# A change to a kernel

A Trainium2 kernel in raw Bass. Each change is traced through the code before it is run; then its result is given, and at the end why.

## The inputs

From the reference program:

~~~python
kernel_name = 'mk_conv_attn_hybrid_d4_conv_nchw128_r2_2f8d71'
~~~

The reference program's inputs, by name, type and shape:

~~~text
x: float32 [8, 64, 32, 32]
L0_conv_w_off: float32 [18, 64, 3, 3]
L0_conv_b_off: float32 [18]
L0_conv_w_main: float32 [64, 64, 3, 3]
L0_conv_b_main: float32 [64]
L1_conv_W_in: float32 [64, 256]
L1_conv_conv_w: float32 [128, 2]
L1_conv_conv_b: float32 [128]
L1_conv_W_x: float32 [128, 36]
L1_conv_W_dt: float32 [4, 128]
L1_conv_b_dt: float32 [128]
L1_conv_A_log: float32 [128, 16]
L1_conv_D: float32 [128]
L1_conv_W_out: float32 [128, 64]
L1_conv_gn_gamma: float32 [64]
L1_conv_gn_beta: float32 [64]
L2_attn_Wq: float32 [64, 64]
L2_attn_bq: float32 [64]
L2_attn_Wk: float32 [64, 64]
L2_attn_bk: float32 [64]
L2_attn_Wv: float32 [64, 64]
L2_attn_bv: float32 [64]
L2_ffn_sigma: float32 [16]
L2_ffn_phi: float32 [2048, 16]
L2_ffn_M_u: float32 [4, 3, 64, 64]
L2_ffn_M_phi_plus: float32 [4, 16, 64, 64]
L2_ffn_M_phi_minus: float32 [4, 16, 64, 64]
L2_ffn_log_weights: float32 [4]
L2_ffn_gumbel: float32 [4]
L3_attn_Wq: float32 [64, 64]
L3_attn_Wk: float32 [64, 64]
L3_attn_Wv: float32 [64, 64]
L3_ffn_router_w: float32 [64, 8]
L3_ffn_router_b: float32 [8]
L3_ffn_expert_w: float32 [8, 64, 64]
L3_ffn_expert_b: float32 [8, 64]
~~~

## The kernel

This version passes the check below. Parts that the changes do not touch are left out, as marked.

~~~python
from contextlib import ExitStack
import numpy as np
import concourse.bass as bass
from concourse import mybir
F32 = mybir.dt.float32
BF16 = mybir.dt.bfloat16
I32 = mybir.dt.int32
U32 = mybir.dt.uint32
ALU = mybir.AluOpType
ACT = mybir.ActivationFunctionType
AX = mybir.AxisListType
P = 128
BATCH, C, H, W = 8, 64, 32, 32
L = H * W
PAIRS = BATCH // 2
BLK = L // P
TAPS = 9
KTILES = (TAPS + 1) // 2
# ... lines 19 to 23 left out
EXPERTS = 8
STU_EXPERTS = 4
HALF = L // 2
TOEP = HALF + 1
GROUPS = 2 * BLK
SLOTS = 4
NEG = -1.0e12
SCORE_SCALE = 1.0 / float(np.sqrt(L))
SEGMENTS = [(0, 64, 0), (64, 128, 1), (128, 256, 2), (256, 512, 3)]
# ... lines 33 to 39 stand in the diff
    def up(self, n=1):
        self.raised += n
        return self.sem, n
    def at(self, i, n):
        return self.sem, i * self.per_pair + (n + self.base)
def shape_constants():
    r = np.arange(P)
    ident = np.eye(P)
    mean_of = lambda g: (r[:, None] // g == r[None, :] // g) / g
    mask = np.where(r[None, :] > r[:, None], NEG / SCORE_SCALE, 0.0)
    tok = np.arange(L).reshape(BLK, P)
    lin = np.linspace(-1.0, 1.0, H).astype(np.float32)
    base = np.zeros((P, 2, BLK, 2, 3))
    base[:, :, :, 0, :] = lin[tok % W].T[:, None, :, None]
    base[:, :, :, 1, :] = lin[tok // W].T[:, None, :, None]
    rank = np.broadcast_to(np.arange(EXPERTS, 0, -1), (P, EXPERTS))
    pick = (r[:, None] % 32 == np.arange(32)[None, :]) * 1.0
    parts = [ident, mean_of(2), mean_of(16), mean_of(64), mask, base.reshape(P, -1), rank, pick]
    return np.ascontiguousarray(np.concatenate(parts, 1).astype(np.float32))
def hybrid_kernel(nc, x, consts, w_off, b_off, w_main, b_main, W_in, conv_w, conv_b, W_x, W_dt, b_dt,
# ... lines 60 to 63 left out
    with ctx:
        def sb(name, shape, dt=F32):
            return ctx.enter_context(nc.sbuf_tensor(name, shape, dt))
        signals = []
        def sig(name, per_pair=0, base=0):
            s = Signal(ctx.enter_context(nc.semaphore(name)), per_pair, base)
            signals.append((name, s))
            return s
        v, a, g, t = nc.vector, nc.scalar, nc.gpsimd, nc.tensor
        cst = sb("cst", [P, consts.shape[1]])
        ident, mean2, mean16, mean64, mask = (cst[:, P * n:P * n + P] for n in range(5))
        base = cst[:, 5 * P:5 * P + 96]
        rank = cst[:, 5 * P + 96:5 * P + 104]
        pick = cst[:, 5 * P + 104:5 * P + 136]
        woff = sb("woff", [P, 3, 96])
        wmain = sb("wmain", [P, KTILES, 2, P])
        win = sb("win", [P, 2, 4 * C])
        wxdt = sb("wxdt", [P, DT_RANK])
        wxbc = sb("wxbc", [P, 96])
        wdt = sb("wdt", [DT_RANK, P])
        wout = sb("wout", [P, 2, P])
        sel = sb("sel", [96, 32, P], BF16)
        negA = sb("negA", [P, N_STATE])
# ... lines 87 to 93 stand in the diff
        cols = sb("cols", [P, 12])
        (bmain, cw0, cw1, cb, bdt, dskip, gamma, beta, bq, bk, bv, eps) = (cols[:, n:n + 1] for n in range(12))
        mar = sb("mar", [P, 4, 3, P])
        mixw = sb("mixw", [P, 40])
        spow = sb("spow", [P, FILTERS])
        xin = sb("xin", [P, L])
        XF = sb("XF", [P, L])
        own_slots = sb("own_slots", [P, 2, TAPS * CORNERS * C])
        stream = sb("stream", [P, TAPS * CORNERS * C])
        samples = [sb(f"samples{n}", [P, TAPS, C]) for n in range(2)]
        coord = sb("coord", [P, 7, 96])
        wsplit = sb("wsplit", [P, GROUPS, 2, 3, 2])
        index = sb("index", [P, GROUPS, TAPS], U32)
        cweight = sb("cweight", [P, GROUPS, CORNERS, TAPS])
        sa = sb("sa", [P, 32])
        sbm = sb("sbm", [P, 32])
        sd = sb("sd", [P, 16])
        toep = [stream[:, 2 * TOEP * n:2 * TOEP * (n + 1)].rearrange("p (o m) -> p o m", o=2) for n in range(2)]
        lent = sb("lent", [P, 2 * L + 2 + 2 * 8 * P])
        XB = lent[:, 0:L]
        upad = lent[:, L:2 * L + 2]
# ... lines 115 to 120 stand in the diff
            return F[:, n, :]
# ... lines 122 to 128 stand in the diff
            def __init__(self, beside_b, ahead):
                wide_tiles = all_tiles[:, (19 if beside_b else ST) * L:]
                quarter = KTILES * HALF
# ... lines 132 to 135 left out
                self.offT = F[0:96, 15 if beside_b else 14, :]
                places = [own_slots[:, 0, :], own_slots[:, 1, :], stream[:]]
                if not beside_b:
                    places += [all_tiles[:, 13 * L:13 * L + TAPS * CORNERS * C]]
                self.slots = [w.rearrange("p (k n c) -> p k n c", k=TAPS, c=C) for w in places]
                self.ps_mean, self.ps_xnT, self.ps_offT, self.ps_offs = ps[0], ps[1], ps[0], ps[0]
                self.ahead = ahead
                if ahead:
# ... lines 144 to 147 left out
                    self.offT = F[0:96, 15, :]
# ... lines 149 to 154 left out
        in_attention, beside_b, in_scan = Places(False, False), Places(True, False), Places(False, True)
        def places(ja):
            return in_scan if not isinstance(ja, int) else beside_b if ja == 1 else in_attention
# ... lines 158 to 163 stand in the diff
        zeroed, loaded, tabled, mraw_in = sig("zeroed"), sig("loaded"), sig("tabled"), sig("mraw_in")
        boot_v, boot_a, ready, mspec_ok = sig("boot_v"), sig("boot_a"), sig("ready"), sig("mspec_ok")
        mixing_in, cleared, early, setup_done = sig("mixing_in"), sig("cleared"), sig("early"), sig("setup_done")
        RAW_LOADS = 7
        vA, vB, vC, vD = sig("vA", STEPS_A), sig("vB", STEPS_B), sig("vC", STEPS_C), sig("vD", STEPS_D)
# ... lines 169 to 174 left out
        pool_tick = sig("pool_tick", GROUPS, base=1)
        index_ok = sig("index_ok", 1)
        gathered = [sig(f"gathered{n}", 16 * TAPS * GROUPS // SLOTS) for n in range(SLOTS)]
        sample_ok = sig("sample_ok", GROUPS, base=1)
# ... lines 179 to 209 left out
        ld1 = LayerNorm("ld1", late, lambda j: upad, LN0, LN1, ps[0], ps[1])
        ld2 = LayerNorm("ld2", late, lambda j: upad, LN0, LN1, ps[2], ps[3])
# ... lines 212 to 218 left out
        conv_used = sig("conv_used", 4 * FILTERS, base=1)
        stu_ps = sig("stu_ps", 1)
        qkv_ps, qkv_ok = sig("qkv_ps", 3), sig("qkv_ok", 3)
# ... lines 222 to 231 stand in the diff
        out_v = out.rearrange("(i b) c h w -> i (b c) (h w)", b=2)
        col_of = lambda w: w.rearrange("(p a) -> p a", a=1)
        row_of = lambda w: w.rearrange("(a p) -> a p", a=1)
        bcast_row = lambda w: row_of(w).broadcast_to([P, w.shape[0]])
        image = [slice(0, C), slice(C, P)]
        groups = [(h, 4 * tq + b) for tq in range(2) for h in range(2) for b in range(4)]
        def run(eng, scan, attention):
# ... lines 239 to 242 left out
                attention(j - 1, j + 1)
            scan(PAIRS - 1, PAIRS - 2)
            scan(None, PAIRS - 1, PAIRS - 2)
# ... lines 246 to 252 stand in the diff
            gathers[-1] += [("turn", GROUPS - 1)]
            units = [("turn", m) for m in range(started - 1)]
            for q in range(GROUPS):
                units += [("query", q)] + (gathers.pop(0) if len(gathers) > 2 else []) + [("values", q)]
            units += [("router", 0)] + gathers.pop(0) + [("router", 1)] + [u for g in gathers for u in g] + [("router", 2)]
            return units + [("expert", m) for m in range(GROUPS)]
# ... lines 259 to 263 left out
        def gather_share(s):
            units = []
            for m in range(GROUPS):
# ... lines 267 to 277 left out
        def _(sp):
            def load(dst, src, s=loaded):
                sp.dma_start(dst, src).then_inc(*s.up(16))
# ... lines 281 to 294 left out
            for r in image:
                load(F[r, 8, 0:12 * C].rearrange("p (i r e) -> p i r e", i=4, e=C), M_u.rearrange("i r d e -> d i r e"), mraw_in)
            load(mixw[:, 0:4], bcast_row(log_weights), mraw_in)
            load(mixw[:, 4:8], bcast_row(gumbel), mraw_in)
            load(spow[:], bcast_row(sigma), mraw_in)
            assert mraw_in.raised == 16 * RAW_LOADS
            def load_rest():
                for h, r in enumerate(image):
                    for kk in range(KTILES):
                        for aa in range(2 if kk < KTILES - 1 else 1):
                            load(wmain[C * aa:C * aa + C, kk, h, r], w_main[2 * kk + aa])
                    load(win[r, h, :], W_in)
                    load(wout[:, h, r], W_out)
                    for n, w in enumerate((Wq2, Wk2, Wv2)):
                        load(wqkv2[r, n, r], w)
# ... lines 310 to 316 stand in the diff
                for dst, src in ((cb, conv_b), (bdt, b_dt), (dskip, D)):
                    load(dst, col_of(src))
                load(cols[:, 1:3], conv_w)
                load(wxdt[:], W_x[:, 0:DT_RANK])
                for q in range(3):
                    load(wxbc[:, 32 * q:32 * q + 32], W_x[:, DT_RANK:])
                load(wdt[:], W_dt)
                load(negA[:], A_log)
                load(brouter[:], bcast_row(router_b))
            def store_mixing():
                for e in range(STU_EXPERTS):
                    sg = 3 - e
                    sp.wait_ge(*mspec_ok.at(0, e + 1))
                    for odd in range(2):
                        load(mixing[:, :, 2 * sg + odd, :].rearrange("k d e -> d k e"),
# ... lines 332 to 425 left out
        def _(act):
# ... lines 427 to 451 left out
            def scan(jb, jc, jd=None, ja=None, jn=None):
# ... lines 453 to 459 left out
                def rows(h):
                    act.wait_ge(*xdbl_ps.at(jb, 2 * h + 1))
                    a.copy(bcs[h], ps[2][0:96, :]).then_inc(*bc_hi.up())
                    act.wait_ge(*xdbl_ps.at(jb, 2 * h + 2))
                    a.copy(F[0:DT_RANK, Y[h], :], ps[3][0:DT_RANK, :]).then_inc(*dtlow_ok.up())
# ... lines 465 to 470 left out
                if jb is not None and jc is None:
                    act.wait_ge(*x1_ok.at(jb, 2))
                    a.copy(XF[:], xin[:]).then_inc(*xcopy_ok.up())
# ... lines 474 to 496 left out
                if jb is not None:
                    step(1)
                    if jc is not None:
                        act.wait_ge(*lc2.x.at(jc, 1))
                        a.copy(XF[:], xin[:]).then_inc(*xcopy_ok.up())
# ... lines 502 to 510 left out
                if jc is not None:
                    act.wait_ge(*lc2.ok.at(jc, 1))
                    pad = cpad(jc)[:]
                    for c in range(2):
                        last = a.copy(F[:, RING, HALF * c:HALF * c + HALF].rearrange("p (j s) -> p j s", j=4),
                                      bass.AP(pad.tensor, pad.offset + 2 + c + 2 * (P - 1), [[pad.ap[0][0], P], [2 * P, 4], [-2, P]]))
                    last.then_inc(*urev_ok.up())
                    act.wait_ge(*uT_ps.at(jc, 1))
                    a.copy(f(UT), ps[1][:]).then_inc(*uT_ok.up())
                for s in range(NS):
# ... lines 521 to 528 left out
                    if jc is not None:
# ... lines 530 to 533 left out
                        a.copy(ring[m % 4], ps[1][:, 0:HALF]).then_inc(*conv_a.up())
# ... lines 535 to 551 left out
            def start(jd):
                for n in range(3):
                    act.wait_ge(*qkv_ps.at(jd, n + 1))
                    a.copy(f((Q, K, V)[n]), ps[2 + n % 2][:]).then_inc(*qkv_ok.up())
# ... lines 556 to 564 left out
            def chunk_copies(m, jd):
                for c, (j, b0, b1) in enumerate(chunks):
                    if j == m:
# ... lines 568 to 570 left out
                        a.copy(pts[c % 4][:, 0:P * (b1 - b0)], ps[2 + m % 2][:, HALF:HALF + P * (b1 - b0)]).then_inc(*pT_ok.up())
# ... lines 572 to 574 left out
            def copy_xnT(ja):
                act.wait_ge(*xnT_ps.at(ja, 1))
                a.copy(places(ja).xnT, places(ja).ps_xnT[:]).then_inc(*xnT_ok.up())
            def copy_offT(half, ja):
# ... lines 579 to 583 left out
                a.copy(offT[64:96, :, 0:W - 1], sums[64:96, :, 1:W]).then_inc(*offT_ok.up())
# ... lines 585 to 594 left out
            def samples_by_channel(m, ja):
# ... lines 596 to 600 left out
                a.copy(st[q % 2][:, 0:4, col:col + P], bank_t0.rearrange("p (k q) -> p k q", q=P)).then_inc(*sampleT.up())
                if m % 4 == 3:
                    a.copy(st[q % 2][0:C, 4, :], bank_t1[0:C, :]).then_inc(*sampleT4.up())
            def work(jd, ja, units):
                for unit, m in units:
                    if unit == "norm" and ja is not None:
                        rstd_A(ja)
                        copy_xnT(ja)
                    if unit == "offsets" and ja is not None:
                        copy_offT(m, ja)
                    if unit == "turn" and ja is not None:
                        samples_by_channel(m, ja)
                    if unit == "query" and jd is not None:
                        chunk_copies(m, jd)
                    if unit == "values" and jd is not None and m + 1 < GROUPS:
                        probabilities(m + 1, jd)
                    if unit == "router" and m == 0 and jd is not None:
                        square(ld2, jd)
                        rstd(ld2, jd)
# ... lines 620 to 628 stand in the diff
                if first_pair(ja):
                    setup()
                if jd is not None:
# ... lines 632 to 637 left out
        def _(pe):
            def mm(o, w, r, start=True, stop=True):
                return t.matmul(o, w, r, start=start, stop=stop)
            def add(o, w, r):
                return t.matmul(o, w, r, start=False, stop=False, skip_group_check=True)
            def wide(o, w, r, start=True, stop=True):
                for q in range(2):
                    s = slice(HALF * q, HALF * q + HALF)
                    last = mm(o[:, s], w, r[:, s], start, stop)
# ... lines 647 to 653 left out
            def scan(jb, jc, jd=None, ja=None, jn=None):
                source = XF if jc is None else xin
                def project(h):
# ... lines 657 to 663 left out
                    wide(ps[2], win[:, h, 0:P], source).then_inc(*xz_ps.up())
                    wide(ps[3], win[:, h, P:2 * P], source).then_inc(*xz_ps.up())
# ... lines 666 to 669 left out
                def step_size(h):
                    pe.wait_ge(*dtlow_ok.at(jb, h + 1))
                    wide(ps[3], wdt[:], F[0:DT_RANK, Y[h], :]).then_inc(*dtp_ps.up())
                def linear(n, w, dst):
                    wide(dst, wqkv2[:, w, :], cpad(jc)[:, 2:]).then_inc(*lin_ps.up())
# ... lines 675 to 708 left out
                if jc is not None:
                    variance(lc2, jc)
                    pe.wait_ge(*urev_ok.at(jc, 1))
                    for n in range(BLK):
                        last = t.transpose(ps[1][:, P * n:P * n + P], F[:, RING, P * n:P * n + P], ident)
                    last.then_inc(*uT_ps.up())
# ... lines 715 to 719 left out
                def convolve(m):
# ... lines 721 to 725 left out
                    for j in range(4):
                        n = HALF - P * j
                        last = mm(ps[1][:, HALF * (m % 2) + P * j:HALF * (m % 2) + HALF], uT[:, 4 * src + j, :],
                                  toep[k % 2][:, odd, lag:lag + n], j == 0, j == 3)
                    last.then_inc(*conv_ps.up())
                def mix(m):
                    k, ap, odd = m // 4, m // 2 % 2, m % 2
                    pe.wait_ge(*(conv_a if m % 2 == 0 else conv_v).at(jc, m // 2 + 1))
                    for s0, s1, sg in SEGMENTS:
                        last = add(ps[0][:, HALF * ap + s0:HALF * ap + s1], mring[k % 2][:, 2 * sg + odd, :], ring[m % 4][:, s0:s1])
                    last.then_inc(*conv_used.up())
# ... lines 737 to 781 left out
                if jc is not None:
                    mix(2 * NS - 1)
                    for ap in range(2):
                        for s0, s1, sg in SEGMENTS:
                            for tap in range(3):
                                o = 2 + ap - tap + 2 * s0
                                last = add(ps[0][:, HALF * ap + s0:HALF * ap + s1], mar[:, sg, tap, :], cpad(jc)[:, o:o + 2 * (s1 - s0) - 1:2])
                    last.then_inc(*stu_ps.up())
                    mean(ld1, jc)
                if jb is not None:
                    pe.wait_ge(*y2_ok.at(jb, 2))
                    for q in range(2):
                        s = slice(HALF * q, HALF * q + HALF)
                        for h in range(2):
                            last = mm(ps[2][:, s], wout[:, h, :], F[:, Y[h], s], h == 0, h == 1)
                    last.then_inc(*mout_ps.up())
                    pe.wait_ge(*statB_in.at(jb, 1))
                    mm(ps[3][:, 0:2], mean16, sbm[:, 16:18]).then_inc(*statB_out.up())
# ... lines 800 to 804 left out
            def scores(m, jd):
# ... lines 806 to 809 left out
                for s0 in range(0, n, HALF):
                    s1 = min(n, s0 + HALF)
                    last = mm(ps[2 + m % 2][:, s0:s1], F[r, Q, P * qb:P * qb + P], F[r, K, s0:s1])
                last.then_inc(*score_ps.up())
            def turn(c, jd):
# ... lines 815 to 819 left out
                for n in range(b0, b1):
                    last = t.transpose(ps[2 + j % 2][:, HALF + P * (n - b0):HALF + P * (n - b0) + P], F[:, PR[j % 2], P * n:P * n + P], ident)
                last.then_inc(*pT_ps.up())
            def values(c, jd):
# ... lines 824 to 826 left out
                for n in range(b0, b1):
                    last = mm(ps[2 + j % 2][:, 0:C], pts[c % 4][:, P * (n - b0):P * (n - b0) + P], vtok[:, n, C * h:C * h + C],
                              n == 0, n == qb)
                last.then_inc(*pv_done.up())
            def convolve_samples(q, ja):
# ... lines 832 to 835 left out
                for kk in range(KTILES):
                    n = P if kk < KTILES - 1 else C
                    last = mm(bank_conv, wmain[0:n, kk, q % 2, :], st[q % 2][0:n, kk, :],
                              q % 2 == 0 and kk == 0, q % 2 == 1 and kk == KTILES - 1)
                last.then_inc(*conv_q.up())
# ... lines 841 to 846 left out
            def turn_samples(m, ja):
# ... lines 848 to 857 left out
                t.transpose(bank_t1[0:C, P * (m % 4):P * (m % 4) + P], sm[:, P * 4:P * 4 + C], ident).then_inc(*sample_ps.up())
                if m >= 4 and m % 4 == 0:
                    convolve_samples(m // 4 - 1, ja)
                if m == GROUPS - 1:
                    convolve_samples(3, ja)
            def router(part, jd):
                if part == 0:
                    pe.wait_ge(*ctx_ok.at(jd, GROUPS))
                    for n in range(BLK):
                        last = t.transpose(ps[2][:, P * n:P * n + P], F[:, CTX, P * n:P * n + P], ident)
                    last.then_inc(*ctxT_ps.up())
                    mean(ld2, jd)
                    variance(ld2, jd)
                if part == 2:
                    pe.wait_ge(*ld2.ok.at(jd, 1))
                    for n in range(BLK):
                        last = mm(ps[2][:, 16 * n:16 * n + 16], upad[:, 2 + P * n:2 + P * n + P],
# ... lines 875 to 891 stand in the diff
                wide(ps[3], wqkv3[:, 1, :], upad[:, 2:]).then_inc(*qkv_ps.up())
                pe.wait_ge(*qkv_ok.at(jd, 1))
                for n in range(BLK):
                    last = mm(ps[2][:, P * n:P * n + P], upad[:, 2 + P * n:2 + P * n + P], wqkv3[:, 2, :])
                last.then_inc(*qkv_ps.up())
                pe.wait_ge(*qkv_ok.at(jd, 3))
                scores(0, jd)
            def average(ja):
                pe.wait_ge(*statA_in.at(ja, 1))
                mm(places(ja).ps_mean[:, 0:2], mean2, sa[:, 16:18]).then_inc(*statA_out.up())
            def turn_x(ja):
                pe.wait_ge(*xn_ok.at(ja, 1))
                for n in range(BLK):
                    tile = places(ja).xpad[:, 1 + 4 * n:5 + 4 * n, :].rearrange("p y x -> p (y x)")
                    last = t.transpose(places(ja).ps_xnT[:, P * n:P * n + P], tile, ident)
                last.then_inc(*xnT_ps.up())
            def offsets(half, ja):
                for dy in range(3):
                    rows = places(ja).xpad[:, H // 2 * half + dy:H // 2 * half + dy + H // 2, :].rearrange("p y x -> p (y x)")
                    last = mm(places(ja).ps_offT[0:96, HALF * half:HALF * half + HALF], woff[:, dy, :], rows, dy == 0, dy == 2)
                last.then_inc(*offT_ps.up())
# ... lines 913 to 934 left out
            def turn_offsets(ja):
                pe.wait_ge(*offT_ok.at(ja, 2))
                for n in range(BLK):
                    last = mm(places(ja).ps_offs[:, 12 * n:12 * n + 12], places(ja).offT[:, P * n:P * n + P], pick[0:96, 0:12])
                last.then_inc(*off_ps.up())
            def work(jd, ja, units):
                for unit, m in units:
# ... lines 942 to 944 left out
                    if unit == "offsets" and ja is not None:
                        offsets(m, ja)
                    if unit == "turn offsets" and ja is not None:
                        turn_offsets(ja)
                    if unit == "turn" and ja is not None:
                        turn_samples(m, ja)
                    if unit == "query" and jd is not None:
                        query(m, jd)
                    if unit == "values" and jd is not None:
# ... lines 954 to 956 left out
                    if unit == "router" and jd is not None:
                        router(m, jd)
# ... lines 959 to 971 stand in the diff
                if first_pair(ja):
                    pe.wait_ge(*loaded.at(0, loaded.raised))
# ... lines 974 to 981 left out
            run(pe, scan, attention)
        @block.vector
# ... lines 984 to 990 stand in the diff
            v.memset(eps, 1.0e-5)
            v.memset(upad[:, 0:2], 0.0).then_inc(*zeroed.up())
            dve.wait_ge(*early.at(0, early.raised))
            for h, r in enumerate(image):
                taps = woff[r].rearrange("p y (x c) -> p (y x) c", c=32)
                given = F[r, 16, 0:TAPS * 18].rearrange("p (k o) -> p k o", o=18)
# ... lines 997 to 999 left out
            def setup():
# ... lines 1001 to 1003 left out
                boot(v.tensor_reduce(mw(16, 1), mw(8), AX.X, ALU.max))
                boot(v.tensor_scalar(mw(8), mw(8), mw(16, 1), None, ALU.subtract))
# ... lines 1006 to 1021 left out
                for e in range(STU_EXPERTS):
# ... lines 1023 to 1025 left out
                    for odd in range(2):
                        n = held[odd].rearrange("p (k e) -> p k e", e=C)
                        boot(v.tensor_tensor(n, flat(e), flat(4 + e), ALU.subtract if odd else ALU.add))
                        boot(v.tensor_tensor(n, n, sbc, ALU.mult))
                        if e == 0:
                            boot(v.tensor_scalar(F[0:C, spec_tile(sg, odd), :], held[odd], mixw[0:C, 24:25], None, ALU.mult))
                        else:
                            boot(v.scalar_tensor_tensor(out=F[0:C, spec_tile(sg, odd), :], in0=held[odd], scalar=mixw[0:C, 24 + e:25 + e],
                                                        in1=F[0:C, spec_tile(sg + 1, odd), :],
                                                        op0=ALU.mult, op1=ALU.add))
                    v.memset(sbm[:, 31:32], 0.0).then_inc(*mspec_ok.up())
                    for r in image:
                        mu = F[r, 8, 3 * C * e:3 * C * e + 3 * C].rearrange("p (k e) -> p k e", e=C)
                        if e == 0:
                            boot(v.tensor_scalar(mar[r, sg, :, r], mu, mixw[r, 24:25], None, ALU.mult))
                        else:
                            boot(v.scalar_tensor_tensor(out=mar[r, sg, :, r], in0=mu, scalar=mixw[r, 24 + e:25 + e],
# ... lines 1043 to 1048 stand in the diff
                dve.wait_ge(*s.at(i, (s.raised - 1) % s.per_pair + 1))
            def channel_stats(src, small, s, i, stat_in):
                for q in range(2):
                    ins = v.bn_stats(small[:, 6 * q:6 * q + 6], src[:, HALF * q:HALF * q + HALF])
                link(ins, s, i)
                v.tensor_copy(small[:, 28:29], eps)
                link(v.bn_aggr(small[:, 16:18], small[:, 0:12].rearrange("p (a b) -> p a b", a=2)), s, i)
                v.scalar_tensor_tensor(out=small[:, 17:18], in0=small[:, 16:17], scalar=small[:, 16:17], in1=small[:, 17:18],
                                       op0=ALU.mult, op1=ALU.add).then_inc(*stat_in.up())
            def group_variance(small, s, i, stat_out, psum, var_ok):
                dve.wait_ge(*stat_out.at(i, 1))
                link(v.tensor_copy(small[:, 24:26], psum), s, i)
                link(v.scalar_tensor_tensor(out=small[:, 18:19], in0=small[:, 24:25], scalar=small[:, 24:25],
                                            in1=small[:, 25:26], op0=ALU.mult, op1=ALU.subtract), s, i)
                v.tensor_scalar(small[:, 19:20], small[:, 18:19], -1.0, 1.0e-5, ALU.mult, ALU.add).then_inc(*var_ok.up())
            def center(n, i):
                dve.wait_ge(*n.mean.at(i, 1))
                v.tensor_tensor(f(n.t0), n.src(i)[:], n.p0[:], ALU.subtract).then_inc(*n.cent.up())
            def normalise(n, i):
                dve.wait_ge(*n.rstd.at(i, 1))
                v.tensor_tensor(n.dst(i)[:, 2:], f(n.t0), f(n.t1), ALU.mult).then_inc(*n.ok.up())
            def scan(jb, jc, jd=None, ja=None, jn=None):
                def causal_conv(h):
                    dve.wait_ge(*xh_pre.at(jb, h + 1))
                    v.scalar_tensor_tensor(out=F[:, HC[h], 1:], in0=ps[2][:, 0:L - 1], scalar=cw0, in1=F[:, HC[h], 1:],
                                           op0=ALU.mult, op1=ALU.add).then_inc(*conv2.up())
                def split_rows(h):
                    rest = F[0:C, HS, :]
# ... lines 1077 to 1079 left out
                    v.tensor_tensor(bcs[h][0:32, :], rest[0:32, :], bcs[h][0:32, :], ALU.subtract).then_inc(*bc_ok.up())
                    dve.wait_ge(*bc_ok.at(jb, h + 1))
                def step_sizes(h):
# ... lines 1083 to 1090 left out
                    v.tensor_tensor(f(DTX[h]), f(DT[h]), f(XC[h]), ALU.mult).then_inc(*dtx_ok.up())
# ... lines 1092 to 1128 left out
                def input_term(s):
                    dve.wait_ge(*b_ps.at(jb, s + 1))
                    v.tensor_tensor(f(DBX[s % 2]), f(DTX[s // N_STATE]), ps[2][:], ALU.mult).then_inc(*bin_ok.up())
                def finish_y(h):
                    dve.wait_ge(*ysum.at(jb, N_STATE * (h + 1)))
                    link(v.scalar_tensor_tensor(out=f(Y[h]), in0=f(XC[h]), scalar=dskip, in1=f(Y[h]), op0=ALU.mult, op1=ALU.add), vB, jb)
                    v.tensor_tensor(f(Y[h]), f(Y[h]), f(SZ[h]), ALU.mult).then_inc(*y2_ok.up())
                if jb is not None:
                    input_term(0)
                for s in range(NS):
                    if jb is not None:
# ... lines 1140 to 1144 left out
                        v.tensor_tensor_scan(f(HS), f(DA[s % 2]), f(DBX[s % 2]), 0.0, ALU.mult, ALU.add).then_inc(*scan_ok.up())
# ... lines 1146 to 1156 left out
                        v.tensor_tensor(f(Y[h]) if n == 0 else f(HC[n % 2]), f(HS), ps[3][:], ALU.mult).then_inc(*hc_ok.up())
# ... lines 1158 to 1163 left out
                    if jc is not None:
# ... lines 1165 to 1168 left out
                        v.tensor_copy(ring[m % 4], ps[1][:, HALF:L]).then_inc(*conv_v.up())
# ... lines 1170 to 1189 left out
                if jb is not None:
# ... lines 1191 to 1196 left out
                    v.tensor_tensor(sbm[:, 22:23], beta, sbm[:, 23:24], ALU.subtract).then_inc(*aff_ok.up())
# ... lines 1198 to 1209 left out
            def shift(ja):
# ... lines 1211 to 1216 left out
                v.tensor_scalar(xpad[:, 1:1 + H, :], xin[:].rearrange("p (y x) -> p y x", y=H), sa[:, 24:25],
                                sa[:, 20:21], ALU.subtract, ALU.mult).then_inc(*xn_ok.up())
            def positions(i, parts=range(POSITION_PARTS)):
# ... lines 1220 to 1247 left out
                if 4 in parts:
                    v.tensor_tensor(index[:].rearrange("p g (x y) -> p g x y", x=3), cg(5)[:, :, 0, :].unsqueeze(3).broadcast_to([P, GROUPS, 3, 3]),
                                    cg(6)[:, :, 1, :].unsqueeze(2).broadcast_to([P, GROUPS, 3, 3]), ALU.add).then_inc(*index_ok.up())
# ... lines 1251 to 1267 left out
            def add_conv(tq, i):
                dve.wait_ge(*conv_q.at(i, 2 * tq + 2))
                half = xin[:, HALF * tq:HALF * tq + HALF]
                v.scalar_tensor_tensor(out=half, in0=bank_conv, scalar=bmain, in1=half, op0=ALU.add, op1=ALU.add).then_inc(*x1_ok.up())
            def row_max(m, jd):
                n = P * (m % BLK + 1)
# ... lines 1274 to 1276 left out
                link(v.tensor_tensor(sc[:, n - P:n], sc[:, n - P:n], mask, ALU.add), vD, jd)
                link(v.tensor_reduce(sd[:, nm + 1:nm + 2], sc[:, 0:n], AX.X, ALU.max), vD, jd)
                v.tensor_scalar(sd[:, nm:nm + 1], sd[:, nm + 1:nm + 2], -SCORE_SCALE, None, ALU.mult).then_inc(*negmax.up())
            def context(j, jd):
                h, qb = j // BLK, j % BLK
                last_chunk = max(c for c, ch in enumerate(chunks) if ch[0] == j)
                dve.wait_ge(*pv_done.at(jd, last_chunk + 1))
# ... lines 1284 to 1290 stand in the diff
                    dve.wait_ge(*ctxT_ps.at(jd, 1))
                    v.tensor_tensor(late(jd)[:], late(jd)[:], ps[2][:], ALU.add).then_inc(*ld2.x.up())
                    center(ld2, jd)
                if part == 1:
                    normalise(ld2, jd)
                if part == 2:
                    dve.wait_ge(*log_ps.at(jd, 1))
                    rt = lambda n: route[:, n, :, :]
                    top = lambda n: rtop[:, n, :]
                    wide8 = lambda ap: ap.unsqueeze(2).broadcast_to([P, GROUPS, EXPERTS])
                    perg = lambda ap: ap.unsqueeze(1).broadcast_to([P, GROUPS, EXPERTS])
                    step = lambda ins: link(ins, vD, jd)
                    step(v.tensor_tensor(rt(0), ps[2][:, 0:P].rearrange("p (g e) -> p g e", e=EXPERTS), perg(brouter[:]), ALU.add))
                    for r in range(2):
                        lg = rt(0) if r == 0 else rt(4)
                        step(v.tensor_reduce(top(r), lg, AX.X, ALU.max))
                        step(v.tensor_tensor(rt(1), lg, wide8(top(r)), ALU.is_ge))
                        step(v.tensor_tensor(rt(1), rt(1), perg(rank), ALU.mult))
                        step(v.tensor_reduce(top(3), rt(1), AX.X, ALU.max))
                        step(v.tensor_tensor(rt(2 + r), rt(1), wide8(top(3)), ALU.is_equal))
                        if r == 0:
                            step(v.tensor_scalar(rt(5), rt(2), -1.0e30, None, ALU.mult))
                            step(v.tensor_tensor(rt(4), rt(0), rt(5), ALU.add))
                    v.tensor_tensor(top(2), top(1), top(0), ALU.subtract).then_inc(*top_in.up())
                    dve.wait_ge(*top_exp.at(jd, 1))
                    step(v.tensor_scalar(top(4), top(2), 1.0, None, ALU.add))
                    step(v.reciprocal(top(4), top(4)))
# ... lines 1318 to 1335 stand in the diff
                        stats(ja)
                        variance(ja)
                        shift(ja)
                    if unit == "positions" and ja is not None:
                        positions(ja)
                    if unit == "gather" and ja is not None:
# ... lines 1342 to 1344 left out
                    if unit == "turn" and ja is not None:
                        if m == 10:
                            add_conv(0, ja)
                        if m == GROUPS - 1:
                            add_conv(1, ja)
                    if unit == "query" and jd is not None and m >= 1:
                        context(m - 1, jd)
                    if unit == "values" and jd is not None and m + 1 < GROUPS:
                        row_max(m + 1, jd)
                    if unit == "router" and jd is not None:
                        router(m, jd)
# ... lines 1356 to 1362 stand in the diff
            def attention(jd, ja):
                whole = ja is not None and not places(ja).ahead
                if whole:
# ... lines 1366 to 1376 left out
            for name, s, times in (("STEPS_A", vA, 3), ("STEPS_B", vB, 3), ("STEPS_C", vC, 3), ("STEPS_D", vD, 3)):
# ... lines 1378 to 1416 left out
~~~

## The check

Each version is built for the chip and then run in the instruction-level simulator with its race detector on. The run must end, and the outputs must be finite and agree with the reference within bounds. A version can fail by a data race, a semaphore race, a deadlock, NaN or inf, wrong values, a read of memory that it has not written, or a refusal by the build. The simulator fills memory that was never written with NaN and refuses most reads of bytes that still belong to an earlier tile.

## Change 1, to the kernel above

~~~diff
--- before.py
+++ after.py
@@ -33,7 +33,7 @@
 STEPS_A = 49
 STEPS_B = 18
 STEPS_C = 2
-STEPS_D = 66
+STEPS_D = 68
 class Signal:
     def __init__(self, sem, per_pair, base):
         self.sem, self.per_pair, self.base, self.raised = sem, per_pair, base, 0
@@ -87,7 +87,8 @@
         wqkv2 = sb("wqkv2", [P, 3, P])
         wqkv3 = sb("wqkv3", [P, 3, P])
         wrouter = sb("wrouter", [P, 2, EXPERTS])
-        wexp = sb("wexp", [P, EXPERTS, C])
+        wexp = sb("wexp", [P, EXPERTS, P])
+        selg = sb("selg", [96, EXPERTS, P], BF16)
         bexp = sb("bexp", [2 * EXPERTS, P])
         boff = sb("boff", [P, 18])
         brouter = sb("brouter", [P, EXPERTS])
@@ -115,6 +116,7 @@
         mring = [lent[:, 2 * L + 2 + 8 * P * n:2 * L + 2 + 8 * P * (n + 1)].rearrange("p (s c) -> p s c", s=8) for n in range(2)]
         route = sb("route", [P, 9, GROUPS, EXPERTS])
         rtop = sb("rtop", [P, 6, GROUPS])
+        gate3 = sb("gate3", [P, BLK, 3, 32])
         all_tiles = sb("all_tiles", [P, 22 * L + 192])
         F = all_tiles[:, 0:22 * L].rearrange("p (n l) -> p n l", l=L)
         def f(n):
@@ -122,7 +124,7 @@
         SZ, XC, DT, DTX, Y = (0, 1), (2, 3), (4, 5), (6, 7), (17, 18)
         BCS, DA, DBX, HC, KV, HS = 8, (9, 10), (11, 12), (13, 14), 15, 16
         UT, RING = 19, 20
-        Q, K, V, PR, PT, CTX, MO, TMP, LN0, LN1, OUT = 0, 1, 2, (3, 4), 5, 7, 8, 9, 11, 12, 16
+        Q, K, V, PR, PT, CTX, TMP, LN0, LN1, OUT = 0, 1, 2, (3, 4), 5, 7, 9, 11, 12, 16
         ST = 17
         ps = [ctx.enter_context(nc.psum_tensor(f"ps{n}", [P, L], F32)) for n in range(4)]
         class Places:
@@ -158,6 +160,8 @@
         bcs = [F[0:96, BCS, HALF * h:HALF * h + HALF].bitcast(BF16) for h in range(2)]
         ring = [F[:, RING + n // 2, HALF * (n % 2):HALF * (n % 2) + HALF] for n in range(4)]
         pts = [F[:, PT + n // 2, HALF * (n % 2):HALF * (n % 2) + HALF] for n in range(4)]
+        gate_rows = F[0:96, Q, 0:HALF].bitcast(BF16)
+        gate_f32 = F[0:2 * EXPERTS, K, :]
         bank_conv = ps[0][:, 0:HALF]
         bank_t0, bank_t1 = ps[1][:, 0:HALF], ps[1][:, HALF:L]
         NS = 2 * N_STATE
@@ -222,10 +226,9 @@
         score_ps, negmax, probs, ctx_ps, ctx_ok = (sig(n, GROUPS) for n in ("score_ps", "negmax", "probs", "ctx_ps", "ctx_ok"))
         chunks = [(j, b0, min(b0 + 4, j % BLK + 1)) for j in range(GROUPS) for b0 in range(0, j % BLK + 1, 4)]
         pT_ps, pT_ok, pv_done = (sig(n, len(chunks)) for n in ("pT_ps", "pT_ok", "pv_done"))
-        ctxT_ps, log_ps, top_in, top_exp, gate_ok, gateT_ps, gateT_ok = (
-            sig(n, 1) for n in ("ctxT_ps", "log_ps", "top_in", "top_exp", "gate_ok", "gateT_ps", "gateT_ok"))
-        exp_ps, exp_read, moe_ok = (sig(n, GROUPS) for n in ("exp_ps", "exp_read", "moe_ok"))
-        moe_ps = sig("moe_ps", 1)
+        ctxT_ps, log_ps, top_in, top_exp, gate_ok, gateT_ps, gateT_ok, gate_hi, gate_split = (
+            sig(n, 1) for n in ("ctxT_ps", "log_ps", "top_in", "top_exp", "gate_ok", "gateT_ps", "gateT_ok", "gate_hi", "gate_split"))
+        gate_ps, gated, exp_done = (sig(n, GROUPS) for n in ("gate_ps", "gated", "exp_done"))
         out_ok = sig("out_ok", 1, base=1)
         stored = sig("stored", 16, base=1)
         x_v = x.rearrange("(i b) c h w -> i (b c) (h w)", b=2)
@@ -246,7 +249,6 @@
             attention(PAIRS - 1, None)
         SETUP_AT = 3
         AHEAD = 2
-        GATES_AT = 2
         def attention_order(ja):
             started = AHEAD if ja is not None and places(ja).ahead else 0
             gathers = [[("gather", m)] + ([("turn", m - 1)] if m else []) for m in range(started, GROUPS)]
@@ -310,7 +312,7 @@
                     for n, w in enumerate((Wq3, Wk3, Wv3)):
                         load(wqkv3[r, n, r], w)
                     load(wrouter[r, h, :], router_w)
-                    load(wexp[r, :, :], expert_w.rearrange("e d c -> d e c"))
+                    load(wexp[r, :, r], expert_w.rearrange("e d c -> d e c"))
                     load(bexp[EXPERTS * h:EXPERTS * h + EXPERTS, r], expert_b)
                     for dst, src in ((bmain, b_main), (gamma, gn_gamma), (beta, gn_beta), (bq, bq2), (bk, bk2), (bv, bv2)):
                         load(dst[r, :], col_of(src))
@@ -620,9 +622,10 @@
                     if unit == "router" and m == 2 and jd is not None:
                         act.wait_ge(*top_in.at(jd, 1))
                         a.activation(rtop[:, 2, :], rtop[:, 2, :], ACT.Exp).then_inc(*top_exp.up())
-                    if unit == "expert" and m == GATES_AT and jd is not None:
+                    if unit == "expert" and m == 0 and jd is not None:
                         act.wait_ge(*gateT_ps.at(jd, 1))
-                        a.copy(F[0:2 * EXPERTS, Q, :], ps[2][0:2 * EXPERTS, :]).then_inc(*gateT_ok.up())
+                        a.copy(gate_rows, ps[2][0:96, :]).then_inc(*gate_hi.up())
+                        a.copy(gate_f32, ps[2][0:2 * EXPERTS, :]).then_inc(*gateT_ok.up())
             def attention(jd, ja):
                 if ja is not None and not places(ja).ahead:
                     work(None, ja, [("norm", 0), ("offsets", 0), ("offsets", 1)])
@@ -875,17 +878,27 @@
                                   wrouter[:].rearrange("p b e -> p (b e)"))
                     last.then_inc(*log_ps.up())
             def experts(m, jd):
-                n, h = m // 2, m % 2
-                r = image[h]
+                e, q = m // 2, m % 2
+                if m == 0:
+                    pe.wait_ge(*gate_ok.at(jd, 1))
+                    for b in range(BLK):
+                        last = t.transpose(ps[2][0:96, P * b:P * b + P], gate3[:, b, :, :].rearrange("p r c -> p (r c)"), ident)
+                    last.then_inc(*gateT_ps.up())
+                    pe.wait_ge(*gate_split.at(jd, 1))
                 if m >= 2:
-                    pe.wait_ge(*exp_read.at(jd, m - 1))
-                if m == GATES_AT:
-                    gates = route[:, 8, :, :].rearrange("p g e -> p (g e)")
-                    for b in range(BLK):
-                        last = t.transpose(ps[2][0:16, P * b:P * b + P], gates[:, 16 * b:16 * b + 16], ident)
-                    last.then_inc(*gateT_ps.up())
-                mm(ps[3][:, HALF * h:HALF * h + HALF], upad[r, 2 + P * n:2 + P * n + P],
-                   wexp[r, :, :].rearrange("p e c -> p (e c)")).then_inc(*exp_ps.up())
+                    pe.wait_ge(*gated.at(jd, m - 1))
+                mm(ps[3][:, HALF * q:HALF * q + HALF], selg[:, e, :], gate_rows[:, HALF * q:HALF * q + HALF]).then_inc(*gate_ps.up())
+                if m == 0:
+                    pe.wait_ge(*gateT_ok.at(jd, 1))
+                    for h in range(2):
+                        t.matmul(ps[2][:, HALF * h:HALF * h + HALF], bexp[:], gate_f32[:, HALF * h:HALF * h + HALF], start=True, stop=False,
+                                 skip_group_check=True)
+                else:
+                    apply_expert(m - 1, jd)
+            def apply_expert(m, jd):
+                e, q = m // 2, m % 2
+                pe.wait_ge(*gated.at(jd, m + 1))
+                add(ps[2][:, HALF * q:HALF * q + HALF], wexp[:, e, :], F[:, TMP + q, 0:HALF]).then_inc(*exp_done.up())
             def start(jd):
                 pe.wait_ge(*ld1.ok.at(jd, 1))
                 wide(ps[2], wqkv3[:, 0, :], upad[:, 2:]).then_inc(*qkv_ps.up())
@@ -959,13 +972,7 @@
                     if unit == "expert" and jd is not None:
                         experts(m, jd)
             def finish(jd):
-                pe.wait_ge(*gateT_ok.at(jd, 1))
-                for n in range(BLK):
-                    pe.wait_ge(*moe_ok.at(jd, 2 * n + 2))
-                    s = slice(P * n, P * n + P)
-                    mm(ps[2][:, s], bexp[:], F[0:2 * EXPERTS, Q, s], True, False)
-                    last = mm(ps[2][:, s], F[:, MO, s], ident, False, True)
-                last.then_inc(*moe_ps.up())
+                apply_expert(GROUPS - 1, jd)
             def attention(jd, ja):
                 if ja is not None and not places(ja).ahead:
                     work(None, ja, [("norm", 0), ("offsets", 0), ("offsets", 1), ("turn offsets", 0)])
@@ -984,7 +991,7 @@
         def _(dve):
             boot = lambda ins: (ins.then_inc(*boot_v.up()), dve.wait_ge(*boot_v.at(0, boot_v.raised)))
             based = [s for _, s in signals if s.base]
-            for tile in (woff, wmain, win, wout, wqkv2, wqkv3, wrouter, bexp, mar, mring[0], mring[1]):
+            for tile in (woff, wmain, win, wout, wqkv2, wqkv3, wrouter, wexp, gate3, bexp, mar, mring[0], mring[1]):
                 last = v.memset(tile[:], 0.0)
                 if based:
                     last.then_inc(based.pop().sem, 1)
@@ -1043,6 +1050,9 @@
                                                         in1=mar[r, sg + 1, :, r], op0=ALU.mult, op1=ALU.add))
                 dve.wait_ge(*boot_a.at(0, 4))
                 v.tensor_scalar(negA[:], negA[:], -1.0, None, ALU.mult)
+                for b in range(2):
+                    v.tensor_copy(selg[:, :, C * b:C * b + C],
+                                  pick[0:96, EXPERTS * b:EXPERTS * b + EXPERTS].unsqueeze(2).broadcast_to([96, EXPERTS, C]))
                 v.tensor_copy(sel[:], pick[0:96, :].unsqueeze(2).broadcast_to([96, 32, P])).then_inc(*setup_done.up())
             def link(ins, s, i):
                 ins.then_inc(*s.up())
@@ -1284,7 +1294,6 @@
                 link(v.reciprocal(sd[:, 6 + j % 2:7 + j % 2], sd[:, 4 + j % 2:5 + j % 2]), vD, jd)
                 v.tensor_scalar(F[:, CTX, P * qb + C * h:P * qb + C * h + C], ps[2 + j % 2][:, 0:C], sd[:, 6 + j % 2:7 + j % 2],
                                 None, ALU.mult).then_inc(*ctx_ok.up())
-            mo = f(MO).rearrange("p (n b c) -> p n b c", n=BLK, b=2)
             def router(part, jd):
                 if part == 0:
                     context(GROUPS - 1, jd)
@@ -1318,18 +1327,21 @@
                     step(v.tensor_tensor(top(5), top(4), top(2), ALU.mult))
                     step(v.tensor_tensor(rt(6), rt(2), wide8(top(4)), ALU.mult))
                     step(v.tensor_tensor(rt(7), rt(3), wide8(top(5)), ALU.mult))
-                    v.tensor_tensor(rt(8), rt(6), rt(7), ALU.add).then_inc(*gate_ok.up())
-                    dve.wait_ge(*gate_ok.at(jd, 1))
+                    thrice = lambda ap: ap.rearrange("p (n b) e -> p n (b e)", b=2).unsqueeze(2).broadcast_to([P, BLK, 3, 2 * EXPERTS])
+                    v.tensor_tensor(gate3[:, :, :, 0:2 * EXPERTS], thrice(rt(6)), thrice(rt(7)), ALU.add).then_inc(*gate_ok.up())
             def experts(m, jd):
-                n, h = m // 2, m % 2
-                dve.wait_ge(*exp_ps.at(jd, m + 1))
+                q = m % 2
+                if m == 0:
+                    rest = F[0:C, V, :]
+                    dve.wait_ge(*gate_hi.at(jd, 1))
+                    link(v.tensor_tensor(rest, ps[2][0:C, :], gate_rows[0:C, :], ALU.subtract), vD, jd)
+                    link(v.tensor_copy(gate_rows[0:C, :], rest), vD, jd)
+                    v.tensor_tensor(gate_rows[0:32, :], rest[0:32, :], gate_rows[0:32, :], ALU.subtract).then_inc(*gate_split.up())
+                dve.wait_ge(*gate_ps.at(jd, m + 1))
                 if m >= 2:
-                    dve.wait_ge(*moe_ok.at(jd, m - 1))
-                tmp = F[:, TMP + h, 0:HALF].rearrange("p (e c) -> p e c", c=C)
-                v.tensor_tensor(tmp, ps[3][:, HALF * h:HALF * h + HALF].rearrange("p (e c) -> p e c", c=C),
-                                route[:, 8, m, :].unsqueeze(2).broadcast_to([P, EXPERTS, C]), ALU.mult).then_inc(*exp_read.up())
-                dve.wait_ge(*exp_read.at(jd, m + 1))
-                v.tensor_reduce(mo[:, n, h, :], tmp.rearrange("p e c -> p c e"), AX.X, ALU.add).then_inc(*moe_ok.up())
+                    dve.wait_ge(*exp_done.at(jd, m - 1))
+                v.tensor_tensor(F[:, TMP + q, 0:HALF], upad[:, 2 + HALF * q:2 + HALF * q + HALF], ps[3][:, HALF * q:HALF * q + HALF],
+                                ALU.mult).then_inc(*gated.up())
             def work(jd, ja, units):
                 for unit, m in units:
                     if unit == "norm" and ja is not None:
@@ -1356,7 +1368,7 @@
                     if unit == "expert" and jd is not None:
                         experts(m, jd)
             def finish(jd):
-                dve.wait_ge(*moe_ps.at(jd, 1))
+                dve.wait_ge(*exp_done.at(jd, GROUPS))
                 if last_pair(jd):
                     dve.wait_ge(*stored.at(jd, 0))
                 v.tensor_tensor(f(OUT), late(jd)[:], ps[2][:], ALU.add).then_inc(*out_ok.up())
~~~

### Trace

1. The diff in order.
- `STEPS_D` goes 66 to 68.
- `wexp` widens to [P,8,128]; `selg` [96,8,128] bf16 is new.
- `gate3` [P,8,3,32] is new; `MO` goes.
- `gate_rows` is a bf16 view of tile Q, and `gate_f32` is 16 rows of tile K.
- Semaphores `exp_ps, exp_read, moe_ok, moe_ps` go; `gate_hi, gate_split, gate_ps, gated, exp_done` come.
- `GATES_AT` goes; the `wexp` load becomes block diagonal.
- ScalarE makes two copies of `ps[2]` at expert 0.
- TensorE `experts` becomes gate broadcast into `ps[3]`, bias into `ps[2]`, and `apply_expert` adding into `ps[2]`.
- TensorE `finish` is the last apply.
- The memset list gains `wexp` and `gate3`; setup writes `selg`.
- VectorE writes `gate3`, splits the rows and multiplies `upad` by `ps[3]`; its `finish` waits on `exp_done`.

2. Space. Growth is 2048 (`wexp`) + 2048 (`selg`) + 3072 (`gate3`) = 7168 bytes. The printed tensors sum to about 200,300 bytes, with `all_tiles` at 90,880, `own_slots` at 18,432 and `lent` at 16,392. The Trainium skill's SBUF page gives about 208 KiB usable, 212,992 bytes. Some 12 KB remain, and the unseen sizes are small. Net one more semaphore is small against the 256 on the core, of which some are reserved, though the full list is not printed.

3. `STEPS_D`. `link(..., vD, jd)` is added twice in `experts(0)`. The `gate_ok` instruction was not a link before or after, and none was removed. 66 + 2 = 68.

4. Are the weights initialised? `wexp[r, :, r]` fills two diagonal 64x64 blocks, and the off-diagonal blocks come from the memset. The memset precedes `zeroed` on VectorE, just as for `wqkv3`, whose load stands beside it. `gate3` columns 16 to 31 come from the memset, and 0 to 15 from the new tensor_tensor. The memset loop pops `based` only while it is non-empty, so 13 tiles instead of 11 hand out no extra increments.

5. `selg`. `pick[p,c]` is 1 where p%32 == c. For image b, columns 64b to 64b+63 of `selg[:,e,:]` take `pick[:, 8b+e]`. It is written just before `sel`, whose instruction carries `setup_done`, on the same in-order engine.

6. Gate layout. `rt(6)` is [P,16,8] with group 2n+b. `thrice` gives [P,8,3,16] with column 8b+e, matching `gate3[:, :, :, 0:16]`. Three free dimensions also occur in the `index` add. The transpose of [128,96] for b=0..7 lands in `ps[2][0:96, 128b:128b+128]`: row 32r+8b+e, token block in order. Token order agrees with `upad`.

7. Three-way split. ScalarE writes bf16(g) on rows 0:96. VectorE puts g - hi in `rest` rows 0:64, bf16(rest) in rows 0:64, then rest - mid in rows 0:32. Final rows are 64:96 hi, 32:64 mid and 0:32 low. The selector sums all three, so the gate is restored to near fp32. The links order the in-engine reads after writes.

8. Reuse of Q, K and V. Do old readers remain? Scores and values are done before `pv_done`, the router parts and `gate_ok`; `gateT_ps` follows. The next scan writes these tiles only after later TensorE matmuls, behind the gate and bias matmuls in queue order. TMP tiles 9 and 10 are read by applies that `exp_done` 16 covers before the output add.

9. Pipeline by hand.
- m=0: TensorE waits `gate_ok` 1, transposes, waits `gate_split`, writes `ps[3]` bank 0, waits `gateT_ok`, then puts the bias into both `ps[2]` banks with start=True.
- m=1: writes `ps[3]` bank 1, then waits `gated` 1 and applies 0.
- m=2: waits `gated` 1, which is VectorE finished with bank 0, overwrites it, then waits `gated` 2 and applies 1.
- VectorE m=2 waits `gate_ps` 3 and `exp_done` 1 before rewriting TMP 0.
- m=8: TensorE waits `gated` 7 and applies 7 at `gated` 8; VectorE waits `gate_ps` 9 and `exp_done` 7.
- m=15: TensorE waits `gated` 14, applies 14 at `gated` 15, and `finish` applies 15 at 16. VectorE `finish` waits `exp_done` 16.

There is no cycle, and each semaphore has one raising engine.

10. Accumulation. The bias start=True matmuls write 128 columns of output in each bank, so the written-bits are set everywhere. Fifteen further matmuls per pair do not start; in fact `apply_expert` runs 16 times, eight per bank. None has stop=True; both kinds use `skip_group_check=True`, as `add` into `ps[0]` does, and the Trainium skill's PSUM page says last_mm has no observable effect. The values agree with sum over e of W_e^T(g_e x) plus bias. Operands are legal: bf16 with bf16 for `selg`, fp32 with fp32 elsewhere.

11. `upad` read by VectorE: its writer is VectorE `normalise`. TensorE waits `ld2.ok` before the logits, and VectorE waits `log_ps`, which closes it.

12. Who reads `ps[2]` between `gateT_ps` and the bias? ScalarE runs `a.copy(gate_rows, ps[2][0:96, :]).then_inc(*gate_hi.up())`, and right after it, with no wait, `a.copy(gate_f32, ps[2][0:2 * EXPERTS, :])`. VectorE runs `dve.wait_ge(*gate_hi.at(jd, 1))`, then the subtraction from `ps[2][0:C, :]`. Is anything between the second copy and the subtraction? `gateT_ok` is awaited by TensorE only, and `gate_split` by TensorE only. Nothing orders the two. Both sweep columns 0 to 1023, hence both banks, and both touch partitions 0 to 15, quadrant 0.

13. Is two reads a fault? As bytes, no: neither writes. As banks, the Trainium skill's PSUM page says two engines on one bank and quadrant collide, ScalarE read with VectorE read included, with a hardware error and wrong data in the readers. The two start within a semaphore delay of each other and each lasts about a microsecond, so they overlap on practically every schedule, from the first pair on. The printed scan code differs here: after `bc_hi` on `ps[2]`, `rows` moves to `ps[3]`, and `conv_a` and `conv_v` copies take different banks of `ps[1]`.

14. Weighing. Slots, counts, layout, initialisation and numerics all close. The one open point is the unordered pair of readers of `ps[2]` after `gate_hi`. It counts if the check treats two readers of a PSUM bank as a conflict, and passes silently if only pairs with a write count. The forecast is a bank conflict there, held with moderate confidence.

Verdict before the run: it fails with a data race (chance of passing: 48 in 100).

### Result

The version failed with a data race.

~~~text
PsumBankConflict: PSUM bank conflict (core 0): DVE READ(ps2) and the earlier Activation READ(ps2) both use PSUM bank 4, partitions 0-31, and nothing orders them: the earlier instruction is Activation instruction #293 and engine DVE is only synchronized with Activation instructions through #292.
Prior Instruction I-4823 : ACT TensorCopy out=[dt.float32@all_tiles_set+1024:[[22720, 16], [1, 1024]]] in=[dt.float32@ps2_set:[[1024, 16], [1, 1024]]]  update:S[gateT_ok]++1
Current Instruction I-15711 : DVE TensorTensor wait:S[gate_hi]>=R[DVE_DVE_run_fori_12299_i_snap_12302] out=[dt.float32@all_tiles_set+2048:[[22720, 64], [1, 1024]]] in=[dt.float32@ps2_set:[[1024, 64], [1, 1024]], dt.bfloat16@all_tiles_set:[[45440, 64], [1, 1024]]] op=AluOpType.subtract  update:S[vD]++1
~~~

## Trying a fix

Step 12 found this fault. Activation #293 is the `gate_f32` copy that raises `gateT_ok`; VectorE's subtraction waits only for `gate_hi`, hence "through #292", and both read `ps2` bank 4, partitions 0-31. VectorE must also wait for `gateT_ok` before subtracting.

~~~diff
--- before.py
+++ after.py
@@ -1335,4 +1335,5 @@
                     rest = F[0:C, V, :]
                     dve.wait_ge(*gate_hi.at(jd, 1))
+                    dve.wait_ge(*gateT_ok.at(jd, 1))
                     link(v.tensor_tensor(rest, ps[2][0:C, :], gate_rows[0:C, :], ALU.subtract), vD, jd)
                     link(v.tensor_copy(gate_rows[0:C, :], rest), vD, jd)
~~~

With `gateT_ok` awaited, the second copy has finished before VectorE touches `ps[2]`. That copy needs only `gateT_ps`, so no cycle forms, and `STEPS_D` stays 68 because a wait raises nothing. TensorE still waits for `gate_split` and `gateT_ok` before the bias matmuls. The remaining risk is a second fault hidden behind the first, in left-out users of the tiles or in the open accumulation group. A pass is likely. Chance of passing: 80 in 100.

The patched version passed the check.

The pass confirms the order that the added wait supplies; the patched version was not run on a chip. The patch cures the fault and adds no order beyond that. It gives up only the overlap of the second copy with the subtraction, which was the fault itself, and keeps the rest of the change. The wait for `gate_hi` is now redundant, since `gateT_ok` comes from a later copy on the same engine. The wait is not the only mend: issuing the `gate_f32` copy before the copy that raises `gate_hi` would let the old wait cover both copies; that was not run.

## Why change 1 failed

The deciding rule goes by PSUM bank and quadrant, reads against reads included. It stands in the message and in the skill's PSUM page, which measured a ScalarE read with a VectorE read raising `PSUM_COLLISION`, with mostly wrong data in the colliding readers. Before the change, ScalarE made one copy of the gates out of `ps[2]`, and VectorE's `experts` read `ps[3]` instead. A chip would be harmed whenever the two reads overlap, which is likely here; not run.

The trace in hindsight. The forecast was right. Steps 12 and 13 decided it. Two statements of step 10 are false. "Fifteen further matmuls per pair do not start" is false; the true count is 16, as its own next words say. "The bias start=True matmuls write 128 columns of output in each bank" is false too: each writes `HALF`, 512 columns, on 128 partitions, which is why the written-bits of the whole bank are set. Step 2's "about 200,300 bytes" rested on sizes in left-out lines; the patched version keeps the same tensors, and its pass settles space. The same pass settles the doubts over `STEPS_D`, the accumulation flags, the split and the reuse of Q, K and V as far as the simulator goes. The message settles step 14's doubt: two reads of one bank count.

To carry over. When two different engines access the same PSUM bank and quadrant, check that something orders each pair of accesses, one way or the other, even if every access is a read. A wait for a semaphore raised by the first of several copies does not cover the later copies.
